# Sync-queue schedule of the second layer's expert phase: transposed-row fetches and output stores interleaved with the expert units

A Trainium2 kernel in raw Bass, reviewed for correctness before it was run.

## The reference

~~~python
import numpy as np
import jax
import jax.numpy as jnp
def _softmax(x, axis=-1):
    return jax.nn.softmax(x, axis=axis)
def _gelu(x):
    return jax.nn.gelu(x, approximate=True)
def _silu(x):
    return jax.nn.silu(x)
def _sigmoid(x):
    return jax.nn.sigmoid(x)
def _layernorm(x, axis=-1, eps=1e-05):
    m = jnp.mean(x, axis=axis, keepdims=True)
    v = jnp.var(x, axis=axis, keepdims=True)
    return (x - m) / jnp.sqrt(v + eps)
def _scatter_add(tgt, idx, src, axis=0):
    return tgt.at[idx].add(src)
def _segment_sum(src, seg, n):
    return jax.ops.segment_sum(src, seg, n)
kernel_name = 'mk_flamingo_gated_d2_seqx_r8_f777ac'
def setup_inputs(seed: int=0):
    np.random.seed(seed)
    _w = jnp.asarray
    def _rec_inputs():
        import jax
        import jax.numpy as jnp
        _rk = jax.random.key(seed)
        x = -0.0002928 + 1 * jax.random.normal(jax.random.fold_in(_rk, 1), (32, 128, 128), jnp.float32)
        _lenS = 128 - jax.random.randint(jax.random.fold_in(_rk, 7), (32,), 0, max(1, 128 // 4) + 1, jnp.int32)
        _lenS2 = 120 - jax.random.randint(jax.random.fold_in(_rk, 8), (32,), 0, max(1, 120 // 4) + 1, jnp.int32)
        _ctx_1024P = jax.random.normal(jax.random.fold_in(_rk, 11), (32, 16, 128), jnp.float32)
        _ctx_1024c = jax.random.dirichlet(jax.random.fold_in(_rk, 511), 0.3 * jnp.ones((16,), jnp.float32), (32, 120))
        _ctx_1024t = jnp.einsum('bsk,bkd->bsd', _ctx_1024c, _ctx_1024P)
        _ctx_1024t = _ctx_1024t * jax.lax.rsqrt(jnp.mean(jnp.square(_ctx_1024t)) + 1e-12) * 0.953939
        ctx_1024 = -1.39393e-06 + 0.999914 * (_ctx_1024t + 0.3 * jax.random.normal(jax.random.fold_in(_rk, 611), (32, 120, 128), jnp.float32))
        fside_BxSxS2_0 = jax.random.uniform(jax.random.fold_in(_rk, 12), (32, 128, 120), jnp.float32, 0.0, 1)
        _validS = jnp.arange(128)[None, :] < _lenS[:, None]
        _validS2 = jnp.arange(120)[None, :] < _lenS2[:, None]
        _causal = jnp.tril(jnp.ones((128, 128), dtype=bool))
        mask_BxSxS2_ik1 = jnp.where(jnp.broadcast_to(_validS2[:, None, :], (32, 128, 120)), 1, 0).astype(jnp.int32)
        mask_1x1xSxS2_bk1 = jnp.broadcast_to(_validS2[0:1, None, None, :], (1, 1, 128, 120))
        _g = jax.random.normal(jax.random.fold_in(_rk, 9001), (2, 2), jnp.float32)
        _g = jnp.sign(_g) * jnp.maximum(jnp.abs(_g), 1.0) + (_g == 0) * 1.0
        g_xattn = _g[0]
        g_ffn = _g[1]
        return (x, ctx_1024, fside_BxSxS2_0, mask_BxSxS2_ik1, mask_1x1xSxS2_bk1, g_xattn, g_ffn)
    x, ctx_1024, fside_BxSxS2_0, mask_BxSxS2_ik1, mask_1x1xSxS2_bk1, g_xattn, g_ffn = _rec_inputs()
    def _L0_xattn_setup():
        import jax, jax.numpy as jnp
        import numpy as np
        NUM_HEADS = 16
        HIDDEN = 128
        B, S = (2, 256)
        def _split_heads(x, H):
            b, s, d = x.shape
            return x.reshape(b, s, H, d // H).transpose(0, 2, 1, 3)
        key = jax.random.key(seed)
        ks = jax.random.split(key, 14)
        D = HIDDEN
        scale = 1.0 / np.sqrt(D)
        inp = {'query': jax.random.normal(ks[0], (B, S, D), jnp.float32), 'key_in': jax.random.normal(ks[1], (B, S, D), jnp.float32), 'value': jax.random.normal(ks[2], (B, S, D), jnp.float32), 'group_prob': jax.random.uniform(ks[3], (B, S, S), jnp.float32), 'mask': jax.random.randint(ks[4], (B, S, S), 0, 2, jnp.int32), 'wq_k': jax.random.normal(ks[5], (D, D), jnp.float32) * scale, 'wq_b': jnp.zeros((D,), jnp.float32), 'wk_k': jax.random.normal(ks[6], (D, D), jnp.float32) * scale, 'wk_b': jnp.zeros((D,), jnp.float32), 'wv_k': jax.random.normal(ks[7], (D, D), jnp.float32) * scale, 'wv_b': jnp.zeros((D,), jnp.float32), 'wo_k': jax.random.normal(ks[8], (D, D), jnp.float32) * scale, 'wo_b': jnp.zeros((D,), jnp.float32)}
        return inp
    _L0_xattn_all = _L0_xattn_setup()
    _L0_xattn_in = {k: v for k, v in _L0_xattn_all.items() if k in ('wq_k', 'wq_b', 'wk_k', 'wk_b', 'wv_k', 'wv_b', 'wo_k', 'wo_b')}
    del _L0_xattn_all
    def _L0_ffn_setup():
        import math
        import jax, jax.numpy as jnp
        import numpy as np
        B, S, D, H, E, K = (4, 256, 128, 512, 8, 2)
        CAPACITY_RATIO = 1.05
        key = jax.random.key(seed)
        k0, k1, k2, k3 = jax.random.split(key, 4)
        x = jax.random.normal(k0, (B, S, D), jnp.float32)
        Wg = jax.random.normal(k1, (D, E), jnp.float32) * 0.02
        W1 = jax.random.normal(k2, (E, D, H), jnp.float32) * 0.02
        b1 = jnp.zeros((E, H), jnp.float32)
        W2 = jax.random.normal(k3, (E, H, D), jnp.float32) * 0.02
        b2 = jnp.zeros((E, D), jnp.float32)
        return {'x': x, 'Wg': Wg, 'W1': W1, 'b1': b1, 'W2': W2, 'b2': b2}
    _L0_ffn_all = _L0_ffn_setup()
    _L0_ffn_in = {k: v for k, v in _L0_ffn_all.items() if k in ('Wg', 'W1', 'b1', 'W2', 'b2')}
    del _L0_ffn_all
    def _L1_xattn_setup():
        import jax, jax.numpy as jnp
        import numpy as np
        D_MODEL = 128
        NUM_HEADS = 16
        D_K = D_MODEL // NUM_HEADS
        B, S = (2, 256)
        NEG = -1000000000.0
        def _split_heads(x):
            b, s, _ = x.shape
            return x.reshape(b, s, NUM_HEADS, D_K).transpose(0, 2, 1, 3)
        key = jax.random.key(seed)
        ks = jax.random.split(key, 12)
        sc = 1.0 / np.sqrt(D_MODEL)
        inp = {'q': jax.random.normal(ks[0], (B, S, D_MODEL), jnp.float32), 'k': jax.random.normal(ks[1], (B, S, D_MODEL), jnp.float32), 'v': jax.random.normal(ks[2], (B, S, D_MODEL), jnp.float32), 'mask': jnp.triu(jnp.ones((S, S), bool), k=1)[None, None], 'w_q': jax.random.normal(ks[3], (D_MODEL, D_MODEL), jnp.float32) * sc, 'b_q': jnp.zeros((D_MODEL,), jnp.float32), 'w_k': jax.random.normal(ks[4], (D_MODEL, D_MODEL), jnp.float32) * sc, 'b_k': jnp.zeros((D_MODEL,), jnp.float32), 'w_v': jax.random.normal(ks[5], (D_MODEL, D_MODEL), jnp.float32) * sc, 'b_v': jnp.zeros((D_MODEL,), jnp.float32), 'w_o': jax.random.normal(ks[6], (D_MODEL, D_MODEL), jnp.float32) * sc, 'b_o': jnp.zeros((D_MODEL,), jnp.float32)}
        return inp
    _L1_xattn_all = _L1_xattn_setup()
    _L1_xattn_in = {k: v for k, v in _L1_xattn_all.items() if k in ('w_q', 'b_q', 'w_k', 'b_k', 'w_v', 'b_v', 'w_o', 'b_o')}
    del _L1_xattn_all
    def _L1_ffn_setup():
        import jax, jax.numpy as jnp
        import numpy as np
        TOP_K = 2
        EPS = 1e-09
        key = jax.random.key(seed)
        ks = jax.random.split(key, 6)
        B, T, D, H, E = (4, 256, 128, 256, 8)
        x = jax.random.normal(ks[0], (B, T, D), dtype=jnp.float32)
        Wg = jax.random.normal(ks[1], (E, D), dtype=jnp.float32) * 0.02
        W1 = jax.random.normal(ks[2], (E, 2 * H, D), dtype=jnp.float32) * 0.02
        b1 = jax.random.normal(ks[3], (E, 2 * H), dtype=jnp.float32) * 0.02
        Wo = jax.random.normal(ks[4], (D, H), dtype=jnp.float32) * 0.02
        bo = jax.random.normal(ks[5], (D,), dtype=jnp.float32) * 0.02
        return {'x': x, 'Wg': Wg, 'W1': W1, 'b1': b1, 'Wo': Wo, 'bo': bo}
    _L1_ffn_all = _L1_ffn_setup()
    _L1_ffn_in = {k: v for k, v in _L1_ffn_all.items() if k in ('Wg', 'W1', 'b1', 'Wo', 'bo')}
    del _L1_ffn_all
    return {'x': x, 'ctx_1024': ctx_1024, 'fside_BxSxS2_0': fside_BxSxS2_0, 'mask_BxSxS2_ik1': mask_BxSxS2_ik1, 'mask_1x1xSxS2_bk1': mask_1x1xSxS2_bk1, 'g_xattn': g_xattn, 'g_ffn': g_ffn, 'L0_xattn_wq_k': _L0_xattn_in['wq_k'], 'L0_xattn_wq_b': _L0_xattn_in['wq_b'], 'L0_xattn_wk_k': _L0_xattn_in['wk_k'], 'L0_xattn_wk_b': _L0_xattn_in['wk_b'], 'L0_xattn_wv_k': _L0_xattn_in['wv_k'], 'L0_xattn_wv_b': _L0_xattn_in['wv_b'], 'L0_xattn_wo_k': _L0_xattn_in['wo_k'], 'L0_xattn_wo_b': _L0_xattn_in['wo_b'], 'L0_ffn_Wg': _L0_ffn_in['Wg'], 'L0_ffn_W1': _L0_ffn_in['W1'], 'L0_ffn_b1': _L0_ffn_in['b1'], 'L0_ffn_W2': _L0_ffn_in['W2'], 'L0_ffn_b2': _L0_ffn_in['b2'], 'L1_xattn_w_q': _L1_xattn_in['w_q'], 'L1_xattn_b_q': _L1_xattn_in['b_q'], 'L1_xattn_w_k': _L1_xattn_in['w_k'], 'L1_xattn_b_k': _L1_xattn_in['b_k'], 'L1_xattn_w_v': _L1_xattn_in['w_v'], 'L1_xattn_b_v': _L1_xattn_in['b_v'], 'L1_xattn_w_o': _L1_xattn_in['w_o'], 'L1_xattn_b_o': _L1_xattn_in['b_o'], 'L1_ffn_Wg': _L1_ffn_in['Wg'], 'L1_ffn_W1': _L1_ffn_in['W1'], 'L1_ffn_b1': _L1_ffn_in['b1'], 'L1_ffn_Wo': _L1_ffn_in['Wo'], 'L1_ffn_bo': _L1_ffn_in['bo']}
def reference(x, ctx_1024, fside_BxSxS2_0, mask_BxSxS2_ik1, mask_1x1xSxS2_bk1, g_xattn, g_ffn, L0_xattn_wq_k, L0_xattn_wq_b, L0_xattn_wk_k, L0_xattn_wk_b, L0_xattn_wv_k, L0_xattn_wv_b, L0_xattn_wo_k, L0_xattn_wo_b, L0_ffn_Wg, L0_ffn_W1, L0_ffn_b1, L0_ffn_W2, L0_ffn_b2, L1_xattn_w_q, L1_xattn_b_q, L1_xattn_w_k, L1_xattn_b_k, L1_xattn_w_v, L1_xattn_b_v, L1_xattn_w_o, L1_xattn_b_o, L1_ffn_Wg, L1_ffn_W1, L1_ffn_b1, L1_ffn_Wo, L1_ffn_bo):
    import jax
    import jax.numpy as jnp
    def _L0_xattn_ref(query, key_in, value, group_prob, mask, wq_k, wq_b, wk_k, wk_b, wv_k, wv_b, wo_k, wo_b):
        import jax, jax.numpy as jnp
        import numpy as np
        NUM_HEADS = 16
        HIDDEN = 128
        B, S = (2, 256)
        def _split_heads(x, H):
            b, s, d = x.shape
            return x.reshape(b, s, H, d // H).transpose(0, 2, 1, 3)
        H = NUM_HEADS
        dh = query.shape[-1] // H
        q = _split_heads(query @ wq_k + wq_b, H)
        k = _split_heads(key_in @ wk_k + wk_b, H)
        v = _split_heads(value @ wv_k + wv_b, H)
        logits = jnp.einsum('bhqd,bhkd->bhqk', q, k) / jnp.sqrt(jnp.asarray(dh, q.dtype))
        neg = (1.0 - mask.astype(q.dtype)) * -1000000000.0
        logits = logits + neg[:, None, :, :]
        attn = jax.nn.softmax(logits, axis=-1)
        attn = attn * group_prob[:, None, :, :]
        out = jnp.einsum('bhqk,bhkd->bhqd', attn, v)
        out = out.transpose(0, 2, 1, 3).reshape(query.shape[0], -1, H * dh)
        return out @ wo_k + wo_b
    def _L0_ffn_ref(x, Wg, W1, b1, W2, b2):
        import math
        import jax, jax.numpy as jnp
        import numpy as np
        B, S, D, H, E, K = (4, 256, 128, 512, 8, 2)
        CAPACITY_RATIO = 1.05
        b, s, d = x.shape
        e = Wg.shape[1]
        n = b * s
        cap = int(math.ceil(n * K / e * CAPACITY_RATIO))
        xf = x.reshape(n, d)
        probs = jax.nn.softmax(xf @ Wg, axis=-1)
        topv, topi = jax.lax.top_k(probs, K)
        gates = topv / jnp.sum(topv, axis=-1, keepdims=True)
        eidx = topi.reshape(-1)
        oh = jax.nn.one_hot(eidx, e, dtype=jnp.int32)
        pos = jnp.sum(jnp.cumsum(oh, axis=0) * oh, axis=-1) - 1
        keep = pos < cap
        dest = jnp.where(keep, eidx * cap + pos, e * cap)
        xr = jnp.repeat(xf, K, axis=0)
        buf = jnp.zeros((e * cap + 1, d), x.dtype).at[dest].set(xr)
        expert_in = buf[:e * cap].reshape(e, cap, d)
        h = jax.nn.gelu(jnp.einsum('ecd,edh->ech', expert_in, W1) + b1[:, None, :])
        y = jnp.einsum('ech,ehd->ecd', h, W2) + b2[:, None, :]
        yf = jnp.concatenate([y.reshape(e * cap, d), jnp.zeros((1, d), y.dtype)], axis=0)
        gathered = yf[dest]
        w = (gates.reshape(-1) * keep.astype(gates.dtype))[:, None]
        out = (gathered * w).reshape(n, K, d).sum(axis=1).reshape(b, s, d)
        return out
    def _L1_xattn_ref(q, k, v, mask, w_q, b_q, w_k, b_k, w_v, b_v, w_o, b_o):
        import jax, jax.numpy as jnp
        import numpy as np
        D_MODEL = 128
        NUM_HEADS = 16
        D_K = D_MODEL // NUM_HEADS
        B, S = (2, 256)
        NEG = -1000000000.0
        def _split_heads(x):
            b, s, _ = x.shape
            return x.reshape(b, s, NUM_HEADS, D_K).transpose(0, 2, 1, 3)
        qp = _split_heads(q @ w_q.T + b_q)
        kp = _split_heads(k @ w_k.T + b_k)
        vp = _split_heads(v @ w_v.T + b_v)
        scores = jnp.einsum('bhqd,bhkd->bhqk', qp, kp) / jnp.sqrt(jnp.float32(D_K))
        scores = jnp.where(mask, NEG, scores)
        attn = jax.nn.softmax(scores, axis=-1)
        out = jnp.einsum('bhqk,bhkd->bhqd', attn, vp)
        out = out.transpose(0, 2, 1, 3).reshape(q.shape[0], -1, D_MODEL)
        return out @ w_o.T + b_o
    def _L1_ffn_ref(x, Wg, W1, b1, Wo, bo):
        import jax, jax.numpy as jnp
        import numpy as np
        TOP_K = 2
        EPS = 1e-09
        E = Wg.shape[0]
        gate_logits = jnp.einsum('btd,ed->bte', x, Wg)
        gate_scores = jax.nn.softmax(gate_logits, axis=-1)
        topk_val, topk_idx = jax.lax.top_k(gate_scores, TOP_K)
        topk_val = topk_val / (topk_val.sum(axis=-1, keepdims=True) + EPS)
        comb = (jax.nn.one_hot(topk_idx, E, dtype=x.dtype) * topk_val[..., None]).sum(axis=-2)
        out = jnp.zeros_like(x)
        for e in range(E):
            h = jnp.einsum('btd,hd->bth', x, W1[e]) + b1[e]
            a, b = jnp.split(h, 2, axis=-1)
            g = a * jax.nn.sigmoid(b)
            eo = jnp.einsum('bth,dh->btd', g, Wo) + bo
            out = out + eo * comb[..., e:e + 1]
        return out
    x = x + jnp.tanh(g_xattn[0]) * _L0_xattn_ref(_layernorm(x, axis=-1), ctx_1024, ctx_1024, fside_BxSxS2_0, mask_BxSxS2_ik1, L0_xattn_wq_k, L0_xattn_wq_b, L0_xattn_wk_k, L0_xattn_wk_b, L0_xattn_wv_k, L0_xattn_wv_b, L0_xattn_wo_k, L0_xattn_wo_b)
    x = x + jnp.tanh(g_ffn[0]) * _L0_ffn_ref(_layernorm(x, axis=-1), L0_ffn_Wg, L0_ffn_W1, L0_ffn_b1, L0_ffn_W2, L0_ffn_b2)
    x = x + jnp.tanh(g_xattn[1]) * _L1_xattn_ref(_layernorm(x, axis=-1), ctx_1024, ctx_1024, mask_1x1xSxS2_bk1, L1_xattn_w_q, L1_xattn_b_q, L1_xattn_w_k, L1_xattn_b_k, L1_xattn_w_v, L1_xattn_b_v, L1_xattn_w_o, L1_xattn_b_o)
    x = x + jnp.tanh(g_ffn[1]) * _L1_ffn_ref(_layernorm(x, axis=-1), L1_ffn_Wg, L1_ffn_W1, L1_ffn_b1, L1_ffn_Wo, L1_ffn_bo)
    return x
_drawn_inputs = setup_inputs
def setup_inputs(seed=0):
    import zlib
    import numpy as np
    out = dict(_drawn_inputs(seed))
    spreads = {'g_ffn': (-1.0, 0.6),
     'L0_xattn_wq_b': (0.0, 0.8),
     'L0_xattn_wk_b': (0.0, 0.8),
     'L0_xattn_wv_b': (0.0, 0.1),
     'L0_xattn_wo_b': (0.0, 0.1),
     'L0_ffn_b1': (0.0, 0.8),
     'L0_ffn_b2': (0.0, 0.1),
     'L1_xattn_b_q': (0.0, 0.405),
     'L1_xattn_b_k': (0.0, 0.8),
     'L1_xattn_b_v': (0.0, 0.1),
     'L1_xattn_b_o': (0.0, 0.1)}
    factors = {'L1_ffn_Wg': 4.06,
     'L1_ffn_W1': 3.555,
     'L1_ffn_b1': 8.0,
     'L1_ffn_Wo': 3.488,
     'L1_ffn_bo': 3.912}
    for name, (base, spread) in spreads.items():
        noise = np.random.default_rng([zlib.crc32(name.encode()), seed]).standard_normal(out[name].shape)
        drawn = base * np.exp(spread * noise) if base else spread * noise
        out[name] = jnp.asarray(drawn.astype(out[name].dtype))
    for name, factor in factors.items():
        out[name] = (out[name] * factor).astype(out[name].dtype)
    return out
~~~

## The kernel before

This version deadlocked:

~~~text
DeadlockException: Deadlock detected!
simulate(): machine quiescent with 8 timeline(s) still parked — deadlock:
  core 0 I-12645: parked on SemWait { wait: SyncWait { sync_type: semaphore, id: 231, ant_name: Some("f_xh"), wait_mode: sem_ge_imm, wait_value: Some(3), wait_reg: None }, receive_overhead_ns: 7 }
  core 0 I-12647: parked on DeviceAcquire { device: Engine { engine: DVE, component: WAIT_STAGE }, role: OTHER, parts: DeviceParts { mask: 65535, mode: 0 } }
  core 0 I-14513: parked on SemWait { wait: SyncWait { sync_type: semaphore, id: 235, ant_name: Some("f_gated"), wait_mode: sem_ge_imm, wait_value: Some(44), wait_reg: None }, receive_overhead_ns: 35 }
  core 0 I-14515: parked on DeviceAcquire { device: Engine { engine: Pool, component: WAIT_STAGE }, role: OTHER, parts: DeviceParts { mask: 65535, mode: 0 } }
  core 0 I-15879: parked on SemWait { wait: SyncWait { sync_type: semaphore, id: 219, ant_name: Some("f_xT"), wait_mode: sem_ge_imm, wait_value: Some(8), wait_reg: None }, receive_overhead_ns: 0 }
  core 0 I-6333: parked on SemWait { wait: SyncWait { sync_type: semaphore, id: 241, ant_name: Some("f_x"), wait_mode: sem_ge_imm, wait_value: Some(4), wait_reg: None }, receive_overhead_ns: 12 }
  core 0 I-9574: parked on SemWait { wait: SyncWait { sync_type: semaphore, id: 221, ant_name: Some("xT_in0_"), wait_mode: sem_ge_imm, wait_value: Some(32), wait_reg: None }, receive_overhead_ns: 8 }
[cut]
~~~

Parts that the change does not touch are left out, as marked.

~~~python
from contextlib import ExitStack
import concourse.bass as bass
from concourse import mybir
B, S, S2, D = 32, 128, 120, 128
H = 16
DH = D // H
E = 8
HID0 = 512
HID1 = 256
TOPK = 2
TOKENS = B * S
CAP = -(-TOKENS * TOPK * 105 // (E * 100))
SLOTS = E * CAP
CB = 4
NCH = B // CB
CT = CB * S
CK = CB * S2
RING = 3
RING_Y = 8
PAIRS = H // 2
HALF = 64
SLOT_ROWS = 6 * DH
SHIFT_ROW = SLOT_ROWS
SPARE = HALF - SLOT_ROWS
EPS_LN = 1e-5
EPS_GATE = 1e-9
SCALE = 1.0 / float(DH) ** 0.5
NEG_ADD = -998244352.0
NEG_SET = -float(2 ** 100)
SKIP = float(2 ** 20)
ALU = mybir.AluOpType
ACT = mybir.ActivationFunctionType
# ... lines 33 to 38 left out
AX_X = mybir.AxisListType.X
LAG_T, LAG_AV = 3, 4
STEPS = B + LAG_AV + 1
RING_O = 8
NC0 = HID0 // 128
GW = 3 * 128
GROUPS = [(a, min(GW, CAP - a)) for a in range(0, CAP, GW)]
NG = len(GROUPS)
JOBS = [(e, a, w) for e in range(E) for a, w in GROUPS]
NJ = len(JOBS)
ROUTE_STEPS = 25
WEIGH_STEPS = 17
PAIRS_E = E // 2
R_UP, R_SG, R_GA, R_ACC = 3, 3, 4, 3
UNITS = B * PAIRS_E
# ... lines 54 to 62 left out
NEAR = dict(k_project=0, k_take=1, k_part0=1, k_left0=1, k_part1=2, k_left1=2, k_out=(1, 2, 3), k_fetch=12,
            stat=0, power=1, rstd=2, norm=3, turn=4, turned=5, bias=8,
            q_project=5, q_take=6, q_part0=6, q_left0=6, q_part1=7, q_left1=7, q_out=(6, 7, 8), q_fetch=12)
FAR = dict(k_project=0, k_take=1, k_part0=2, k_left0=3, k_part1=5, k_left1=6, k_out=(4, 7, 9), k_fetch=14,
# ... lines 67 to 70 left out
POST = dict(stat=0, power=2, rstd=4, norm=6, turn=9, turned=10, gate=11, logits=12, top=13, one_hot=14, exp=15,
# ... lines 72 to 74 left out
OUT = dict(den_out=1, den_in=4, invert=7, rden_out=8, rden_in=11, scale=15, project=16, add=17)
def after_slot(j):
    return out_slot(j) + OUT["add"] + 1
SLOTS_MAIN = 4 * STEPS
SLOTS_ALL = after_slot(NCH - 1) + 29
def step_count(n, k):
    return n * ROUTE_STEPS + k if n < NCH else NCH * ROUTE_STEPS + (n - NCH) * WEIGH_STEPS + k
def flamingo(nc, t, out, scratch):
    top = ExitStack()
    def sem(name):
        return top.enter_context(nc.semaphore(name))
    def sems(name, n):
        return [sem(f"{name}{k}_") for k in range(n)]
    def sb(stack, name, shape, dt=F32):
        return stack.enter_context(nc.sbuf_tensor(name, shape, dt))
# ... lines 90 to 115 left out
    ps = top.enter_context(nc.psum_tensor("psum", [128, 8, 512], F32))
# ... lines 117 to 200 left out
    S_BANKS, T_BANKS, BANK_AV = (0, 1), (2, 3, 4), 5
    H_BANKS, TURN_BANKS, Y_BANKS = (0, 1, 2, 3), (4, 5), (6, 7)
    A_BANKS, B_BANKS = (0, 1, 2), (3, 4, 5)
# ... lines 204 to 225 left out
    f_up, f_sig, f_gated, f_sum, f_total = sem("f_up"), sem("f_sig"), sem("f_gated"), sem("f_sum"), sem("f_total")
    f_turn, f_gT, f_out, f_x, out_sem = sem("f_turn"), sem("f_gT"), sem("f_out"), sem("f_x"), sem("out")
    def wait_rows(on, c):
        if c == 0:
# ... lines 230 to 241 left out
    def group_rows(n):
        full_, part_ = divmod(JOBS[n][2], 128)
        return full_, part_
    def order_by_half(a):
# ... lines 246 to 254 left out
    def of_unit(w):
        i, p = divmod(w, PAIRS_E)
        c, b = divmod(i, CB)
        return i, c, b, p
    def row_behind(w, lag, at):
        i, p = divmod(w, PAIRS_E)
        return i - lag if p == at and 0 <= i - lag < B else None
    def tensor_program(pe):
# ... lines 263 to 284 left out
        def project_k(C):
            l, c = divmod(C, NCH)
            bank = misc(("k", C), k_proj, C + 1)
            wait_rows(on, c)
            on.wait_ge(ld_first, 96)
            pe.matmul(bank[:, 0:CK], wk[:, l, :], ctxT[:, c * CK:(c + 1) * CK], start=True, stop=True).then_inc(mm_k, 1)
        def project_v(C):
            l, c = divmod(C, NCH)
            bank = misc(("v", C), v_done, C + 1)
            wait_rows(on, c)
# ... lines 295 to 298 left out
        def scores(l, i, r):
            U, (c, b) = l * B + i, divmod(i, CB)
            G, C, k, bb = 4 * U + r, l * NCH + c, (0 if l else c % 2), (0 if l else b)
            bank = ps[:, S_BANKS[G % 2], 0:4 * S2].rearrange("p (h k) -> p h k", h=4)
# ... lines 303 to 314 left out
        def turn_shift(l, i):
            U = l * B + i
# ... lines 317 to 319 left out
        def weights(l, i, r):
            U, (c, b) = l * B + i, divmod(i, CB)
            G, C, k, bb = 4 * U + r, l * NCH + c, (0 if l else c % 2), (0 if l else b)
            bank = ps[0:S2, T_BANKS[G % 3], :]
# ... lines 324 to 359 left out
        def out_project(l, c):
            C = l * NCH + c
# ... lines 362 to 401 left out
        def attention(l):
# ... lines 403 to 406 left out
            if l == 0:
                project_v(0)
            for s in range(SLOTS_MAIN):
                i, r = divmod(s, 4)
                if 0 <= i - LAG_T < B:
                    weights(l, i - LAG_T, r)
# ... lines 413 to 487 left out
        def down1(i):
            bank = misc(("down", i), f_x, i + 1)
            on.wait_ge(f_gT, i + 1)
            on.wait_ge(ld_f1, 32)
            for hc in range(2):
                ins = pe.matmul(bank[:, 0:D], gT[:, i % 2, hc * S:(hc + 1) * S], vo[:, hc, :], start=(hc == 0), stop=(hc == 1))
            ins.then_inc(f_out, 1)
        def expert1(w):
            i_turn, i_down = row_behind(w, 1, 3), row_behind(w, 2, 1)
            if i_turn is not None:
                turn1(i_turn)
            if i_down is not None:
                down1(i_down)
            if w < UNITS:
                ups1(w)
        attention(0)
        for s in range(SLOTS_MAIN, SLOTS_ALL):
            behind(0, s)
        experts0()
        attention(1)
        for s in range(SLOTS_MAIN, SLOTS_ALL):
            behind(1, s)
            expert1(s - SLOTS_MAIN)
        for w in range(SLOTS_ALL - SLOTS_MAIN, UNITS + 2 * PAIRS_E):
            expert1(w)
    def scalar_program(act):
        on = Waits(act)
# ... lines 515 to 558 left out
        def split_shift(l, i, part):
            U = l * B + i
# ... lines 561 to 567 left out
        def take_shift(l, i):
            U = l * B + i
# ... lines 570 to 576 left out
        def exps(l, i, r):
            U = l * B + i
# ... lines 579 to 582 left out
        def spread_v(l, i):
            U, (c, b) = l * B + i, divmod(i, CB)
            dst, v = vx[:, i % 2, :], v_rows[:, c % 2, b, :]
            rows = list(dst.ap[0])
# ... lines 587 to 596 left out
        def take_sums(l, i):
            U = l * B + i
# ... lines 599 to 640 left out
        def attention(l):
# ... lines 642 to 651 left out
            part1(0, l * NCH)
            for s in range(SLOTS_MAIN):
                i, r = divmod(s, 4)
                if r == 2 and 0 <= i - 1 < B:
                    take_shift(l, i - 1)
# ... lines 657 to 691 left out
        def high_rows(c):
            on.wait_ge(xT_in[c % 2], 16 * (c // 2 + 1))
            on.wait_ge(f_up, 2 * PAIRS_E * CB * (c - 1))
            act.copy(xh[:, c % 2, :], xT1[:, c % 2, :]).then_inc(f_xh, 1)
        def expert1(w):
            i, c, b, p = of_unit(w)
            if w == 0:
                high_rows(0)
                high_weights(0)
                high_weights(1)
            if w < PAIRS_E - 1:
                high_weights(2 * w + 2)
                high_weights(2 * w + 3)
            if b == 1 and p == 0 and c + 1 < NCH:
                high_rows(c + 1)
            if w < UNITS:
                on.wait_ge(f_up, 2 * w + 2)
                on.wait_ge(f_gated, 2 * (w - R_SG) + 2)
# ... lines 710 to 716 left out
        attention(0)
        for s in range(SLOTS_MAIN, SLOTS_ALL):
            early(0, s)
            behind(0, s)
        experts0()
        attention(1)
        for s in range(SLOTS_MAIN, SLOTS_ALL):
            early(1, s)
            behind(1, s)
            expert1(s - SLOTS_MAIN)
        for w in range(SLOTS_ALL - SLOTS_MAIN, UNITS + 2 * PAIRS_E):
            expert1(w)
    def vector_program(dve):
        on = Waits(dve)
# ... lines 731 to 760 left out
        def maxima(l, i, r):
            U = l * B + i
            G = 4 * U + r
# ... lines 764 to 767 left out
        def gate(l, i, p):
            c, b = divmod(i, CB)
            h0, h1 = 8 * p, 8 * p + 6 - p
            on.wait_ge(exp_done, 4 * i + 2 * p + 2)
# ... lines 772 to 792 left out
        def add_out(l, c):
            C = l * NCH + c
# ... lines 795 to 943 left out
        def attention(l):
            for s in range(SLOTS_MAIN):
                i, r = divmod(s, 4)
                early(l, s)
                if i < B:
# ... lines 949 to 992 left out
        def take_out(i):
            on.wait_ge(f_out, i + 1)
            on.wait_ge(rt, step_count(NCH + i // CB, WEIGH_STEPS))
            dve.scalar_tensor_tensor(x[:, i, :], ps[:, bank_of[("down", i)], 0:D], tg_f[:, 1:2], x[:, i, :], ALU.mult, ALU.add).then_inc(f_x, 1)
        def expert1(w):
            i, c, b, p = of_unit(w)
            if w == 0:
                low_rows(0)
                low_weights(0)
                low_weights(1)
            if w < PAIRS_E - 1:
                low_weights(2 * w + 2)
                low_weights(2 * w + 3)
            if b == 1 and p == 0 and c + 1 < NCH:
                low_rows(c + 1)
            if w < UNITS:
                on.wait_ge(f_sig, w + 1)
                on.wait_ge(rt, step_count(NCH + c, 15))
# ... lines 1011 to 1013 left out
                else:
                    m = (PAIRS_E - 1) * i + p - 1
                    dst = ga[:, m % R_GA, :]
                    on.wait_ge(f_sum, m - R_GA + 1)
# ... lines 1018 to 1036 left out
        attention(0)
        for s in range(SLOTS_MAIN, SLOTS_ALL):
            early(0, s)
            behind(0, s)
# ... lines 1041 to 1050 left out
        attention(1)
        for s in range(SLOTS_MAIN, SLOTS_ALL):
            early(1, s)
            behind(1, s)
            expert1(s - SLOTS_MAIN)
        for w in range(SLOTS_ALL - SLOTS_MAIN, UNITS + 2 * PAIRS_E):
            expert1(w)
    def gpsimd_program(pool):
        on = Waits(pool)
# ... lines 1060 to 1077 left out
        def add_bias(C):
            l, c = divmod(C, NCH)
            on.wait_ge(ln_norm[0], CB * (C + 1))
            on.wait_ge(bo_done, 2)
# ... lines 1082 to 1099 left out
        def gate(l, i, p):
            c, b = divmod(i, CB)
            h0, h1 = 8 * p + 6 - p, 8 * p + 8
            on.wait_ge(exp_done, 4 * i + 2 * p + 2)
# ... lines 1104 to 1107 left out
        def send(c, m):
            b, j = divmod(m, TOPK)
            on.wait_ge(rt, step_count(c, 22))
            on.wait_ge(zeroed, 16 * -(-SLOTS // 1024))
# ... lines 1112 to 1150 left out
        def attention(l):
            for s in range(SLOTS_MAIN):
                i, r = divmod(s, 4)
                if r == 0 and 0 <= i - 1 < B:
                    rest_of_shift(l, i - 1)
# ... lines 1156 to 1160 left out
        def less_last(e_):
            on.wait_ge(ld_f1, 32)
            on.wait_ge(ld_last[e_ % 2], 16 * (e_ // 2 + 1))
            pool.tensor_tensor(vw[:, e_, :], vw[:, e_, :], vlast[:, e_ % 2, :], ALU.subtract).then_inc(f_less, 1)
        def expert1(w):
            i, c, b, p = of_unit(w)
            if w >= UNITS:
                return
            if p > 0:
                m = (PAIRS_E - 1) * i + p - 1
                on.wait_ge(f_gated, 2 * w + 2)
                on.wait_ge(f_sum, m)
                pool.tensor_tensor(acc[:, i % R_ACC, :], acc[:, i % R_ACC, :], ga[:, m % R_GA, :], ALU.add).then_inc(f_sum, 1)
            if p == PAIRS_E - 1:
                on.wait_ge(f_sum, (PAIRS_E - 1) * (i + 1))
                on.wait_ge(f_turn, i - 1)
                pool.tensor_tensor(total[:, i % 2, :], acc[:, i % R_ACC, 0:HID1], acc[:, i % R_ACC, HID1:2 * HID1], ALU.add).then_inc(f_total, 1)
# ... lines 1178 to 1180 left out
            on.wait_ge(spread2, 1)
            v = vx[:, 0, :]
            rows = list(v.ap[0])
            pool.memset(bass.AP(v.tensor, v.offset + 24, [rows, [128, 4], [33, 3]]), 1.0).then_inc(spread2, 1)
            pool.memset(bass.AP(v.tensor, v.offset + 512 + 24, [rows, [128, 4], [33, 3]]), 1.0).then_inc(spread2, 1)
            pool.memset(bass.AP(v.tensor, v.offset + 96 + 24, [rows, [512, 2], [128, 4]]), 1.0).then_inc(spread2, 1)
        pool.memset(half_c[:], -0.5).then_inc(const, 1)
        clear_ring(0)
        clear_ring(1)
        pool.memset(vx[:], 0.0).then_inc(spread0, 1)
        pool.memset(onesx[:], 0.0).then_inc(spread0, 1)
        on.wait_ge(spread0, 2)
        for g in range(4):
            pool.memset(onesx[:, g, g:g + 1], 1.0).then_inc(spread1, 1)
        powers(0, 0)
        left0(1, 0)
        left1(1, 0)
        masks(0)
        left0(0, 0)
        left1(0, 0)
        add_bias(0)
        attention(0)
        for s in range(SLOTS_MAIN, SLOTS_ALL):
            behind(0, s)
        one_mask()
        for i in range(CB):
            bring(i, 0)
            bring(i, 1)
        powers(0, NCH)
        spread_again()
        for i in range(CB, 2 * CB):
            bring(i, 0)
            bring(i, 1)
        left0(0, NCH)
        left1(0, NCH)
        add_bias(NCH)
        for i in range(2 * CB, 3 * CB):
            bring(i, 0)
            bring(i, 1)
        attention(1)
        for s in range(SLOTS_MAIN, SLOTS_ALL):
            behind(1, s)
            expert1(s - SLOTS_MAIN)
        for w in range(SLOTS_ALL - SLOTS_MAIN, UNITS + 2 * PAIRS_E):
            expert1(w)
    def sync_program(sp):
        on = Waits(sp)
        def load_rows(k, c0, c1):
            sp.dma_start(x[:, c0 * CB:c1 * CB, :], t["x"][:, c0 * CB:c1 * CB, :]).then_inc(ld_rows[k], 16)
            sp.dma_start(ctxT[:, c0 * CK:c1 * CK], t["ctxT"][:, c0 * CK:c1 * CK]).then_inc(ld_rows[k], 16)
        def clear_spares(n):
            for r in range(RING):
                for i in range(2):
                    sp.dma_start(qop[HALF * i + SLOT_ROWS:HALF * (i + 1), r, :, :], t["zeros"]).then_inc(spare_in, 16)
        def ones_rows(r):
            on.wait_ge(kop_zero, r + 1)
            for i in range(2):
                sp.dma_start(kop[HALF * i + SHIFT_ROW:HALF * i + SHIFT_ROW + 3, r, :, i, :], t["ones"][0:3]).then_inc(ones_in[r], 16)
        def part_out(k, C, slot, part, count, same):
            c = C % NCH
            f, p, dram_out, made, left = split_of(k, C)
            width = CK if k else CT
            src = p[:, part:part + 1, :].broadcast_to([D, count, width]) if same else p[:, part:part + count, :]
            if C >= NCH:
                on.wait_ge((k_in if k else q_in)[(C - NCH) % RING], (32 if k else 64) * ((C - NCH) // RING + 1))
            sp.dma_start((k_dram if k else q_dram)[c][:, slot:slot + count, :], src).then_inc(dram_out, 16)
        def parts_out(k, C, p):
            made, left = (k_part, k_left) if k else (q_part, q_left)
            if p < 2:
                on.wait_ge(made, 2 * C + p + 1)
            else:
                on.wait_ge(left, 2 * C + 2)
            slot, part, count, same = (((0, 0, 3, True), (3, 1, 2, True), (5, 2, 1, True)) if k else
                                       ((5, 0, 1, False), (3, 0, 2, False), (0, 0, 3, False)))[p]
            part_out(k, C, slot, part, count, same)
        def ring_free(C):
            on.wait_ge(logit_T, 16 * (C - RING + 1))
        def fetch_q(C):
            r, c = C % RING, C % NCH
            ring_free(C)
            on.wait_ge(spare_in, 96 * (1 + C // NCH))
            for i in range(2):
                rows = slice(HALF * i + SHIFT_ROW, HALF * i + SHIFT_ROW + 3)
                sp.dma_start(qop[rows, r, :, :], t["zeros"][0:3]).then_inc(q_in[r], 16)
            on.wait_ge(q_out, 48 * (C + 1))
            for i in range(2):
                sp.dma_start(qop[HALF * i:HALF * i + SLOT_ROWS, r, :, :],
                             q_dram[c].rearrange("(t i d) s n -> i (d s) t n", i=2, d=DH)[i]).then_inc(q_in[r], 16)
        def fetch_k(C):
            r, c = C % RING, C % NCH
            ring_free(C)
            on.wait_ge(k_out, 48 * (C + 1))
            on.wait_ge(ones_in[r], 32)
            for i in range(2):
                sp.dma_start(kop[HALF * i:HALF * i + SLOT_ROWS, r, :, i, :],
                             k_dram[c].rearrange("(t i d) s n -> i (d s) t n", i=2, d=DH)[i]).then_inc(k_in[r], 16)
        def load_masks(c):
            sl = slice(c * CB, (c + 1) * CB)
            on.wait_ge(neg_done, 2 * c)
            sp.dma_start(att0.m_in[:], t["mask0"][:, sl, :]).then_inc(mask_in, 16)
            sp.dma_start(att0.mT_in[:], t["mask0T"][:, sl, :]).then_inc(mask_in, 16)
        def load_group(c):
            on.wait_ge(gate_v, 2 * CB * (c - 1))
            on.wait_ge(gate_p, 2 * CB * (c - 1))
            sp.dma_start(att0.gT[:, c % 2], t["groupT"][:, c * CB:(c + 1) * CB, :]).then_inc(group_in[c % 2], 16)
        def put_shift(l, i):
            U, (c, b) = l * B + i, divmod(i, CB)
            on.wait_ge(shift_out[U % 2], 16 * (U // 2 + 1))
            on.wait_ge(score, 4 * U + 4)
            for par in range(2):
                src = s_dram[i][par * 3 * PAIRS:(par + 1) * 3 * PAIRS, :].rearrange("(s t) q -> s t q", s=3)
                sp.dma_start(qop[HALF * par + SHIFT_ROW:HALF * par + SHIFT_ROW + 3, (l * NCH + c) % RING, :, b * S:(b + 1) * S], src).then_inc(shift_in[U % 4], 16)
        def zero_slots(k):
            flat = scratch["xe"].rearrange("n d -> (n d)")
            at = k * 128 * 1024
            w = min(1024, (SLOTS * D - at) // 128)
            sp.dma_start(flat[at:at + w * 128].rearrange("(p n) -> p n", p=128), t["zero_rows"][:, 0:w]).then_inc(zeroed, 16)
        def last_row(e_):
            on.wait_ge(f_less, e_ - 1)
            sp.dma_start(vlast[:, e_ % 2, :], t["f1_w1"][D - 1, e_].partition_broadcast(D)).then_inc(ld_last[e_ % 2], 16)
        def bias_row(e_):
            on.wait_ge(f_less, e_ + 1)
            sp.dma_start(vw[D - 1:D, e_, :], t["f1_b1"][e_:e_ + 1, :]).then_inc(ld_b1, 16)
        def send_den(l, c):
            C, o, lo = l * NCH + c, atts[l].oT, (CB * c) % RING_O
            on.wait_ge(o_raw, l * B + CB * (c + 1))
            for j in range(4):
                if l == 0:
                    sp.dma_start(den_dram[c][4 * j:4 * j + 4], o[32 * j:32 * j + 4, 1, lo:lo + CB, :]).then_inc(den_out, 16)
                elif j < 3:
                    sp.dma_start(den_dram[c][j:H:4], o[24 + j:128:32, 0, lo:lo + CB, :]).then_inc(den_out, 16)
                else:
                    sp.dma_start(den_dram[c][3:H:4], o[24:128:32, 1, lo:lo + CB, :]).then_inc(den_out, 16)
        def fetch_den(l, c):
            C = l * NCH + c
            on.wait_ge(den_out, 64 * (C + 1))
            on.wait_ge(inverse, C - 1)
            sp.dma_start(atts[l].den[:, c % 2, :], den_dram[c].rearrange("h b q -> (h b q)").rearrange("(p n) -> p n", p=128)).then_inc(den_in[C % 2], 16)
        def send_inverse(l, c):
            C = l * NCH + c
            on.wait_ge(inverse, C + 1)
            sp.dma_start(inv_dram[c].rearrange("h b q -> (h b q)").rearrange("(p n) -> p n", p=128), atts[l].inv[:, c % 2, :]).then_inc(inv_out, 16)
        def fetch_inverse(l, c):
            C, src, rden = l * NCH + c, inv_dram[c], atts[l].rden
            on.wait_ge(inv_out, 16 * (C + 1))
            on.wait_ge(o_T, C - 1 - l)
            if l == 0:
                sp.dma_start(rden[:, c % 2, :], bass.AP(src.tensor, src.offset, [[CT, H], [0, DH], [1, CT]])).then_inc(inv_in[c % 2], 16)
            else:
                on.wait_ge(o_T, C)
                sp.dma_start(rden[:, 0, :], bass.AP(src.tensor, src.offset, [[CT, H], [0, DH], [1, CT]])).then_inc(inv_in[0], 16)
                sp.dma_start(rden[:, 1, :], bass.AP(src.tensor, src.offset + 3 * CT, [[4 * CT, 4], [0, 32], [1, CT]])).then_inc(inv_in[0], 16)
        def send_xT(c):
            on.wait_ge(f_xT, c + 1)
            sp.dma_start(scratch["xT"][c], xTs[:, :]).then_inc(xT_out, 16)
        def fetch_xT(c):
            on.wait_ge(xT_out, 16 * (c + 1))
            on.wait_ge(f_xh, c - 1)
            on.wait_ge(f_xl, c - 1)
            sp.dma_start(xT1[:, c % 2, :], scratch["xT"][c]).then_inc(xT_in[c % 2], 16)
        def behind(l, s):
            for c in range(NCH):
                o = s - out_slot(c)
                if o == OUT["den_out"]:
                    send_den(l, c)
                if o == OUT["den_in"]:
                    fetch_den(l, c)
                if o == OUT["rden_out"]:
                    send_inverse(l, c)
                if o == OUT["rden_in"]:
                    fetch_inverse(l, c)
                if l == 1 and s - after_slot(c) == POST["turned"] + 1:
                    send_xT(c)
                    if c < 2:
                        fetch_xT(c)
            if l == 0 and s == 0:
                load_rows(1, 2, NCH)
                ones_rows(2)
            if l == 0 and s >= 16 and s - 16 < -(-SLOTS // 1024):
                zero_slots(s - 16)
            for P in range(1, NCH + 2):
                o, C, at = s - start_slot(P), l * NCH + P, prep_at(P)
                with_k, with_q = l == 0 or 1 < P < NCH, P < NCH
                if with_k and o in at["k_out"]:
                    parts_out(1, C, at["k_out"].index(o))
                if with_q and o in at["q_out"]:
                    parts_out(0, C, at["q_out"].index(o))
                if with_q and o == at["q_fetch"]:
                    fetch_q(C)
                if with_k and o == at["k_fetch"]:
                    fetch_k(C)
            if l == 0 and s // 16 + 1 < NCH:
                if s % 16 == 8:
                    load_masks(s // 16 + 1)
                if s % 16 == 12:
                    load_group(s // 16 + 1)
            if l == 1 and s % 8 == 0 and 0 < s // 8 <= E:
                bias_row(s // 8 - 1)
                if s // 8 + 1 < E:
                    last_row(s // 8 + 1)
        def attention(l):
            for s in range(SLOTS_MAIN):
                i, r = divmod(s, 4)
                if r == 3 and 0 <= i - 1 < B:
                    put_shift(l, i - 1)
                behind(l, s)
        def e_fetch(n):
            e_, a, w = JOBS[n]
            full_, part_ = group_rows(n)
            base = e_ * CAP + a
            on.wait_ge(scatter[0], 128 * (NCH // 2))
            on.wait_ge(scatter[1], 128 * (NCH // 2))
            on.wait_ge(e_T, n - 2)
            sp.dma_start(xe[:, n % 3, 0:full_, :], scratch["xe"][base:base + full_ * 128, :].rearrange("(s p) d -> p s d", p=128)).then_inc(e_in[n % NG], 16)
            if part_:
                sp.dma_start(xe[0:part_, n % 3, full_, :], scratch["xe"][base + full_ * 128:base + w, :]).then_inc(e_in[n % NG], 16)
        def e_store(n):
            e_, a, w = JOBS[n]
            full_, part_ = group_rows(n)
            base = e_ * CAP + a
            on.wait_ge(e_y, n + 1)
            sp.dma_start(scratch["y"][base:base + full_ * 128, :].rearrange("(s p) d -> p s d", p=128), yb[:, n % 3, 0:full_, :]).then_inc(y_out[n % NG], 16)
            if part_:
                sp.dma_start(scratch["y"][base + full_ * 128:base + w, :], yb[0:part_, n % 3, full_, :]).then_inc(y_out[n % NG], 16)
        def experts0():
            on.wait_ge(x_new, NCH)
            sp.dma_start(b1[:], t["b1"]).then_inc(ld_w2, 16)
            sp.dma_start(b2[:], t["b2"].partition_broadcast(128)).then_inc(ld_w2, 16)
            for k, (lo, hi) in enumerate(((0, 1), (1, E))):
                sp.dma_start(w1[:, lo:hi], t["w1"][:, lo:hi]).then_inc(ld_e[k], 16)
                sp.dma_start(w2[:, lo:hi], t["w2"][:, lo:hi]).then_inc(ld_e[k], 16)
            e_fetch(0)
            e_fetch(1)
            for n in range(NJ):
                if n + 2 < NJ:
                    e_fetch(n + 2)
                if n >= 1:
                    e_store(n - 1)
            e_store(NJ - 1)
        def store(i, n):
            on.wait_ge(f_x, i + n)
            sp.dma_start(out[:, i:i + n, :], x[:, i:i + n, :]).then_inc(out_sem, 16)
        for dst, src in ((x[:, 0:CB, :], t["x"][:, 0:CB, :]), (ctxT[:, 0:CK], t["ctxT"][:, 0:CK]), (wk[:], t["wk"]),
                         (cols[:], t["cols"]), (ident[:], t["ident"]), (wq[:], t["wq"])):
            sp.dma_start(dst, src).then_inc(ld_first, 16)
        for dst, src in ((g_in, t["g"].partition_broadcast(S)), (bo, t["bo"].partition_broadcast(S)), (wv, t["wv"]),
                         (bv, t["bv"].partition_broadcast(S)), (cbf, t["cbf"]), (wo, t["wo"]), (iota8, t["iota8"]), (wg, t["wg"])):
            sp.dma_start(dst[:], src).then_inc(ld_w, 16)
        load_rows(0, 1, 2)
        clear_spares(0)
        ones_rows(0)
        ones_rows(1)
        load_masks(0)
        load_group(0)
        for p in range(3):
            parts_out(1, 0, p)
        for p in range(3):
            parts_out(0, 0, p)
        fetch_k(0)
        fetch_q(0)
        attention(0)
        for s in range(SLOTS_MAIN, SLOTS_ALL):
            behind(0, s)
        experts0()
        wait_y_out(on, NJ)
        clear_spares(1)
        for dst, src in ((vw, "f1_w1"), (vo, "f1_wo")):
            sp.dma_start(dst[:], t[src]).then_inc(ld_f1, 16)
        last_row(0)
        last_row(1)
        sp.dma_start(vbo[:], t["f1_bo"].partition_broadcast(S)).then_inc(ld_bo1, 16)
        sp.dma_start(att1.m_in[:], t["mask1"]).then_inc(mask_in, 16)
        sp.dma_start(att1.mT_in[:], t["mask1T"]).then_inc(mask_in, 16)
        for p in range(3):
            parts_out(0, NCH, p)
        fetch_q(NCH)
        attention(1)
        for s in range(SLOTS_MAIN, SLOTS_ALL):
            behind(1, s)
        for c in range(NCH - 1):
            if c + 2 < NCH:
                fetch_xT(c + 2)
            store(c * CB, CB)
        for i in range(B - CB, B):
            store(i, 1)
        on.wait_ge(out_sem, 16 * (NCH - 1 + CB))
    with nc.Block() as block:
        block.tensor(tensor_program)
        block.scalar(scalar_program)
        block.vector(vector_program)
        block.gpsimd(gpsimd_program)
        block.sync(sync_program)
    feed.close()
    top.close()
def kernel(**inputs):
    import numpy as np
    import concourse.bacc as bacc
    from concourse import mybir as mb
    from concourse.bass_utils import run_bass_kernel_spmd
    a = {k: np.asarray(v) for k, v in inputs.items()}
    c = np.ascontiguousarray
    import ml_dtypes
    bf = ml_dtypes.bfloat16
    f = np.float32
    eye = np.eye(128)
    wo1 = np.zeros((2, 4, 32, D), f)
    wo1[0, :, 0:24] = a["L1_xattn_w_o"].T.reshape(4, 32, D)[:, 0:24]
    wo1[1, :, 0:8] = a["L1_xattn_w_o"].T.reshape(4, 32, D)[:, 24:32]
    wo1 = wo1.reshape(2, 128, D)
    arrays = {
        "x": c(a["x"].transpose(1, 0, 2)),
        "ctxT": c(a["ctx_1024"].reshape(B * S2, D).T),
        "groupT": c(a["fside_BxSxS2_0"].transpose(2, 0, 1)),
        "mask0": c(a["mask_BxSxS2_ik1"].transpose(1, 0, 2)),
        "mask0T": c(a["mask_BxSxS2_ik1"].transpose(2, 0, 1)),
        "mask1": c(a["mask_1x1xSxS2_bk1"][0, 0]),
        "mask1T": c(a["mask_1x1xSxS2_bk1"][0, 0].T),
        "wq": c(np.stack([a["L0_xattn_wq_k"], a["L1_xattn_w_q"].T], 1)),
        "wk": c(np.stack([a["L0_xattn_wk_k"], a["L1_xattn_w_k"].T], 1)),
        "wv": c(np.stack([a["L0_xattn_wv_k"], a["L1_xattn_w_v"].T], 1)),
        "wo": c(np.stack([a["L0_xattn_wo_k"], wo1[0], wo1[1]], 1)),
        "cols": c(np.stack([a["L0_xattn_wq_b"], a["L0_xattn_wk_b"], a["L1_xattn_b_q"], a["L1_xattn_b_k"]], 1)),
        "bv": c(np.stack([a["L0_xattn_wv_b"], a["L1_xattn_b_v"]])),
        "bo": c(np.stack([a["L0_xattn_wo_b"], a["L1_xattn_b_o"]])),
        "g": c(np.concatenate([a["g_xattn"], a["g_ffn"]])),
        "wg": c(np.stack([a["L0_ffn_Wg"], a["L1_ffn_Wg"].T], 1)),
        "w1": c(a["L0_ffn_W1"].transpose(1, 0, 2)),
        "b1": c(a["L0_ffn_b1"].reshape(E, HID0 // 128, 128).transpose(2, 0, 1)),
        "w2": c(a["L0_ffn_W2"].reshape(E, HID0 // 128, 128, D).transpose(2, 0, 1, 3)),
        "b2": c(a["L0_ffn_b2"]),
        "f1_w1": c(a["L1_ffn_W1"].transpose(2, 0, 1)),
        "f1_b1": c(a["L1_ffn_b1"]),
        "f1_wo": c(a["L1_ffn_Wo"].T.reshape(2, 128, D).transpose(1, 0, 2)),
        "f1_bo": c(a["L1_ffn_bo"]),
        "ident": eye.astype(f),
        "cbf": c(np.concatenate([eye, np.triu(np.ones((128, 128)), 1), np.ones((128, 128))], 1)).astype(bf),
        "iota8": c(np.tile(np.arange(E), (128, 1))).astype(f),
        "ones": np.ones((3, PAIRS, CK)).astype(bf),
        "zeros": np.zeros((SPARE, PAIRS, CT)).astype(bf),
        "zero_rows": np.zeros((128, 1024), f),
    }
    nc = bacc.Bacc("TRN2", target_bir_lowering=False, num_devices=1)
    t = {k: nc.dram_tensor(f"in_{k}", v.shape, mb.dt.from_np(v.dtype), kind="ExternalInput").ap() for k, v in arrays.items()}
    out = nc.dram_tensor("out_x", (S, B, D), F32, kind="ExternalOutput").ap()
    scratch = {
        "q": nc.dram_tensor("scratch_q", (NCH, D, 6, CT), BF16, kind="Internal").ap(),
        "k": nc.dram_tensor("scratch_k", (NCH, D, 6, CK), BF16, kind="Internal").ap(),
        "shift": nc.dram_tensor("scratch_shift", (B, 3 * H, S), BF16, kind="Internal").ap(),
        "xe": nc.dram_tensor("scratch_xe", (SLOTS, D), F32, kind="Internal").ap(),
        "den": nc.dram_tensor("scratch_den", (NCH, H, CB, S), F32, kind="Internal").ap(),
        "inv": nc.dram_tensor("scratch_inv", (NCH, H, CB, S), F32, kind="Internal").ap(),
        "xT": nc.dram_tensor("scratch_xT", (NCH, D, CT), F32, kind="Internal").ap(),
        "y": nc.dram_tensor("scratch_y", (SLOTS, D), F32, kind="Internal").ap(),
    }
    flamingo(nc, t, out, scratch)
    r = run_bass_kernel_spmd(nc, [{f"in_{k}": v for k, v in arrays.items()}], core_ids=[0])
    return c(r.results[0]["out_x"].transpose(1, 0, 2))
~~~

## The change

The earlier version issued the fetches of transposed row chunks 2 to 7, and every output store, only after the sync queue had finished all attention slots. The expert units on the other engines start inside those slots and already need chunk 2. The change gives the sync queue its own `expert1(w)`, paced by the same unit counter as the other engines: it prefetches chunk `c + 2` in the middle of chunk `c` and stores the previous chunk a little later. A short tail stores the last rows one at a time and waits for the output DMAs.

~~~diff
--- before.py
+++ after.py
@@ -1377,8 +1377,17 @@
             if l == 1 and s % 8 == 0 and 0 < s // 8 <= E:
                 bias_row(s // 8 - 1)
                 if s // 8 + 1 < E:
                     last_row(s // 8 + 1)
+        def store(i, n):
+            on.wait_ge(f_x, i + n)
+            sp.dma_start(out[:, i:i + n, :], x[:, i:i + n, :]).then_inc(out_sem, 16)
+        def expert1(w):
+            c, at = divmod(w, PAIRS_E * CB)
+            if at == 8 and c + 2 < NCH:
+                fetch_xT(c + 2)
+            if at == 12 and c > 0:
+                store((c - 1) * CB, CB)
         def attention(l):
             for s in range(SLOTS_MAIN):
                 i, r = divmod(s, 4)
                 if r == 3 and 0 <= i - 1 < B:
@@ -1416,11 +1425,8 @@
                     e_fetch(n + 2)
                 if n >= 1:
                     e_store(n - 1)
             e_store(NJ - 1)
-        def store(i, n):
-            on.wait_ge(f_x, i + n)
-            sp.dma_start(out[:, i:i + n, :], x[:, i:i + n, :]).then_inc(out_sem, 16)
         for dst, src in ((x[:, 0:CB, :], t["x"][:, 0:CB, :]), (ctxT[:, 0:CK], t["ctxT"][:, 0:CK]), (wk[:], t["wk"]),
                          (cols[:], t["cols"]), (ident[:], t["ident"]), (wq[:], t["wq"])):
             sp.dma_start(dst, src).then_inc(ld_first, 16)
         for dst, src in ((g_in, t["g"].partition_broadcast(S)), (bo, t["bo"].partition_broadcast(S)), (wv, t["wv"]),
@@ -1456,12 +1462,12 @@
         fetch_q(NCH)
         attention(1)
         for s in range(SLOTS_MAIN, SLOTS_ALL):
             behind(1, s)
-        for c in range(NCH - 1):
-            if c + 2 < NCH:
-                fetch_xT(c + 2)
-            store(c * CB, CB)
+            expert1(s - SLOTS_MAIN)
+        for w in range(SLOTS_ALL - SLOTS_MAIN, UNITS):
+            expert1(w)
+        store((NCH - 2) * CB, CB)
         for i in range(B - CB, B):
             store(i, 1)
         on.wait_ge(out_sem, 16 * (NCH - 1 + CB))
     with nc.Block() as block:
~~~

## The check

The check is the build for the chip, then a run in the instruction-level simulator with its race detector on. The run must end, and the outputs must be finite and agree with the reference within bounds. The ways it can end:

A. it passes
B. a data race: two accesses to the same memory (SBUF, PSUM or DRAM) that nothing orders, a PSUM bank conflict among them
C. a semaphore race: a wait that different increments can meet, or an increment or clear that is not ordered with a wait and can change what the wait sees
D. deadlock or hang: instructions wait on each other for ever, whether the build finds the cycle, the simulator stops, or the run times out
E. NaN or inf turns up in an output or on the way
F. wrong values: finite, but they differ from the reference by more than the check allows
G. a read of memory that was never written or still holds another tile's data, or an access out of bounds
H. the build refuses the kernel: no space, an operand or instruction that the hardware rules do not allow, or a check of the builder such as low-precision accumulation
I. the chip stops the program with an error

## The review, before the run

Constants: `NCH` = 8, `CB` = 4, `PAIRS_E` = 4, `UNITS` = 128, `SLOTS_MAIN` = 4·37 = 148. One chunk is 16 units.

**The old cycle.** ACT sat in `high_rows(2)` at w = 20, waiting for `xT_in[0]` to reach 32. DVE waited for `f_xh` 3, and Pool waited for `f_gated` 44 (w = 21). PE waited for `f_x` 4. SP sat in `send_xT(7)` on `f_xT` 8, with `fetch_xT(2)` still behind it. Now `fetch_xT(2)` is issued at w = 8. It needs `xT_out` 48, and `send_xT(2)` lies many slots earlier on SP. It also needs `f_xh` 1 and `f_xl` 1, which units at w = 0 give. This cycle is broken.

**Later fetches.** `fetch_xT(c + 2)` at w = 16c + 8 waits for `f_xh` and `f_xl` ≥ c + 1. Those come from `high_rows(c)` and `low_rows(c)` at w = 16(c − 1) + 4. Its consumer is at w = 16(c + 1) + 4, so it is early enough. The values c = 0..5 give chunks 2..7, and `behind` issues 0 and 1, so each chunk is fetched once. Reuse of `xT1[:, c % 2, :]` is covered by the two waits on its readers. Reuse of `xh` is covered by `on.wait_ge(f_up, 2 * PAIRS_E * CB * (c - 1))`.

**Can a store block SP into a new cycle?** `store((c - 1) * CB, CB)` at w = 16c + 12 waits for `f_x` ≥ 4c. The last of these rows is projected by `down1(4c − 1)` at w = 16c + 5, and DVE takes it out after that. The row needs chunk c + 1 at most, fetched at w = 16c − 8. `send_xT(7)` feeds only `fetch_xT(7)`, issued at w = 88. No cycle appears. The unseen part is the exact place of `take_out` on DVE, but units before w = 20 already ran in that order.

**Store count over every trip.** The branch `if at == 12 and c > 0` fires at w = 28, 44, 60, 76, 92, 108 and 124. The two SP loops together cover w = 0..127, so w = 124 is included. There `divmod(124, 16)` is (7, 12), and the branch issues `store(24, 4)`. The line after the loop, `store((NCH - 2) * CB, CB)`, is also `store(24, 4)`. Rows 24..27 of `out` are therefore written twice.

Between the two there is only `on.wait_ge(f_x, i + n)`, the same threshold of 28, already met by the first. Nothing waits on `out_sem`. The second DMA is issued at once, while the first is still in flight, and both write `out[:, 24:28, :]`. The Trainium skill's page "DMA: Bandwidth & Descriptors" says that two DMAs on the same queue are not ordered and that only a completion semaphore orders them. This is an unordered write against write in DRAM. The bytes are equal, so a comparison of values would not show it, but a race detector should.

**`out_sem`.** There are 7 stores in the loop, 1 after it and 4 single rows: 12 DMAs, 192 in total. The final wait is `16 * (NCH - 1 + CB)` = 176, the count for 11. Any 11 of the 12 can meet it, so it no longer proves that the last row has landed. This is a second fault of the same origin, but it comes later in time than the overlapping pair.

**Closed.** Each store reads `x` only after `f_x`, and nothing writes those rows of `x` again. All rows 0..31 are covered, so no output is left unwritten. `store` and `fetch_xT` are defined before they run. No shapes, dtypes or arithmetic change. Units from w = 20 on have not been run before, which leaves a small residue for other faults.

Least trusted place: the tail store after the SP unit loop, against the w = 124 trip.

A 7%, B 60%, C 17%, D 7%, E 1%, F 4%, G 2%, H 1%, I 1%.

Forecast: B.

## The result

The version failed with a data race.

~~~text
RaceCondition: Single-core race (core 0)
WRITE(out_x) without proper synchronization with prior op WRITE(out_x) that updates out to 112, but this WRITE only waited on out >= 64. Both are SDMA packets (numbered per (queue, engine) ring, over the whole run, in the order their producers registered them): prior is packets on HWDGE queue of SP (qSPDynamicHW) engines 0,1,2,3,4,5,6,7,8,9,10,11,12,13,14,15 (#622 on engine 0); current is packets on HWDGE queue of SP (qSPDynamicHW) engines 0,1,2,3,4,5,6,7,8,9,10,11,12,13,14,15 (#623 on engine 0): same ring (engine 0), but no packet from #622 up to (not including) #623 carries DMB or WB, and a  [cut]
Prior Instruction I-15917 :  SP DMACopy wait:S[f_x]>=28 out=[dt.float32@out_x_set+3072:[[4096, 128], [1, 512]]] in=[dt.float32@x_rows_set+3072:[[4096, 128], [1, 512]]] queue=qSPDynamicHW mode=Copy oob_is_err=True cce_op=AluOpType.bypass single_packet=False ant_dge_precooked=True  update:S[out]+=16
Current Instruction I-15918 :  SP DMACopy out=[dt.float32@out_x_set+3072:[[4096, 128], [1, 512]]] in=[dt.float32@x_rows_set+3072:[[4096, 128], [1, 512]]] queue=qSPDynamicHW mode=Copy oob_is_err=True cce_op=AluOpType.bypass single_packet=False ant_dge_precooked=True  update:S[out]+=16
~~~

## The repair

A later version passed the same check. Against the failing version:

~~~diff
--- before.py
+++ after.py
@@ -1460,19 +1460,18 @@
         for p in range(3):
             parts_out(0, NCH, p)
         fetch_q(NCH)
         attention(1)
         for s in range(SLOTS_MAIN, SLOTS_ALL):
             behind(1, s)
             expert1(s - SLOTS_MAIN)
         for w in range(SLOTS_ALL - SLOTS_MAIN, UNITS):
             expert1(w)
-        store((NCH - 2) * CB, CB)
         for i in range(B - CB, B):
             store(i, 1)
         on.wait_ge(out_sem, 16 * (NCH - 1 + CB))
     with nc.Block() as block:
         block.tensor(tensor_program)
         block.scalar(scalar_program)
         block.vector(vector_program)
         block.gpsimd(gpsimd_program)
         block.sync(sync_program)
~~~

## Why

The fault is one output store that is issued twice, by two lines of the new schedule that overlap at one trip.

The first is the branch in the sync queue's new `expert1(w)`: `if at == 12 and c > 0:` followed by `store((c - 1) * CB, CB)`. With `PAIRS_E * CB` = 16, it fires at w = 16c + 12 for c = 1 to 7, which is w = 28, 44, 60, 76, 92, 108 and 124. The two loops that call it cover w = 0 to 127, because the second is `for w in range(SLOTS_ALL - SLOTS_MAIN, UNITS):` and `UNITS` is 128. The trip w = 124 therefore runs, and it issues `store(24, 4)`.

The second line is the tail, `store((NCH - 2) * CB, CB)`, which is also `store(24, 4)`.

The message fits this count. The prior write "updates out to 112", and 112 is 7 · 16, so it is the seventh firing, at w = 124. The access patterns of the two instructions are identical. Both start at offset 3072, which is 24 · 128, and run over 512 elements, which is four rows of 128.

I-15917 carries the wait `S[f_x]>=28`. I-15918 prints no wait at all, which fits, since the same queue had already waited for the threshold 28. SP waits on `out_sem` nowhere before its last line. Being on one ring does not order the two, and the message says so: "no packet from #622 up to (not including) #623 carries DMB or WB".

The 64 in "only waited on out >= 64" has a fitting source, though the message does not give it. `fetch_xT(7)` is issued at w = 88. By then four stores have gone out, at w = 28, 44, 60 and 76, which makes 4 · 16 = 64. `high_rows(7)`, at w = 100 on ACT, waits for that fetch. Row 27, whose units are w = 108 to 111, comes after it, so `f_x` ≥ 28 implies that the fetch has landed. A DMA's completion increment lands only after earlier writes of the same engine, so the four stores have landed too. How the checker itself reaches 64 is not shown.

The duplicate also spoiled a count. The failing version issues 7 + 1 + 4 = 12 output DMAs, 192 in total, while the last line waits for `16 * (NCH - 1 + CB)` = 176. That wait could pass with 16 increments still missing. The run stopped at the race and did not report this.

The repair deletes the line `store((NCH - 2) * CB, CB)` and nothing else. That is a cure, not a silencing: the second writer of rows 24 to 27 is gone. The stores in the loop cover rows 0 to 27, the single-row tail covers rows 28 to 31, and each row is written once. The DMAs number 7 + 4 = 11, so the unchanged wait of 176 is now the full count. The later version passed with no other difference.

The moved `fetch_xT` calls and the position of the in-loop stores have nothing to do with the fault, and the repair leaves them as they were. The earlier deadlock was already broken in the failing version, since SP got past all its expert units to the tail store.

The evidence does not settle whether the short wait of 176 would have been flagged by itself. Keeping the tail store and ending the second loop at w = 123 should cure the fault equally (not run).

## On a chip

The double write should leave the right values, because both DMAs read the same finished rows of `x`, and the printed code shows no later write to them. The possible harm is the last wait: by the Trainium skill's page "DMA: Bandwidth & Descriptors" each engine adds its own increment as it finishes, so 176 of 192 can be reached while part of an output row has yet to land. Whether the end of a program waits for such a DMA anyway is not shown, and none of this was run on a chip.

## The review in hindsight

The review was right, and the step that decided it was listing every firing of the branch and then checking the loop's upper end: "The two SP loops together cover w = 0..127, so w = 124 is included." With `divmod(124, 16)` worked out, the tail line became a visible copy of the same call. It also looked for something that orders the two, found only the threshold of 28 already met, and put B first with 60%.

The count of 12 DMAs against a wait for 11 was correct as a sign that one store was surplus. One sentence is loose: "Any 11 of the 12 can meet it". The semaphore counts engine completions, so the wait is met once 176 of the 192 single increments have landed, and these need not make up whole DMAs.

## What to carry to other kernels

When work moves from a tail into a paced loop, list the loop's firings with real numbers up to its last trip, and compare them with what the tail still issues. Add up the increments of the completion semaphore and set the sum against the final wait: here 12 against 11 pointed at the surplus DMA. Two DMAs that write the same bytes from one queue need something between them that proves the first one complete, such as a wait on its completion semaphore, even when the bytes are equal.
